# A change to a kernel

A Trainium2 kernel in raw Bass. Each change is traced through the code before it is run; then its result is given, and at the end why.

## The inputs

From the reference program:

~~~python
kernel_name = 'mk_vit_tower_d1_tok_img512_r4_83a207'
~~~

The reference program's inputs, by name, type and shape:

~~~text
x: float32 [64, 3, 112, 112]
L0_tok_W_patch: float32 [768, 128]
L0_tok_b_patch: float32 [128]
L0_tok_pos_embed: float32 [1, 49, 128]
L0_tok_W_coord: float32 [128, 8]
L0_tok_b_coord: float32 [8]
L0_tok_W_spinor: float32 [128, 4]
L0_tok_b_spinor: float32 [4]
L0_tok_W_embed: float32 [8, 128]
L0_tok_b_embed: float32 [128]
L0_tok_ln_gamma: float32 [128]
L0_tok_ln_beta: float32 [128]
L0_tok_W_out: float32 [128, 128]
L0_tok_b_out: float32 [128]
L0_attn_Lambda_re: float32 [128, 64]
L0_attn_Lambda_im: float32 [128, 64]
L0_attn_P: float32 [128, 64, 2]
L0_attn_B: float32 [128, 64, 2]
L0_attn_C: float32 [128, 64, 2]
L0_attn_D: float32 [128]
L0_attn_log_step: float32 [128]
L0_ffn_gate_w: float32 [8, 128]
L0_ffn_gate_b: float32 [8]
L0_ffn_sw1: float32 [2, 512, 128]
L0_ffn_sb1: float32 [2, 512]
L0_ffn_sw2: float32 [2, 128, 512]
L0_ffn_sb2: float32 [2, 128]
L0_ffn_rw1: float32 [8, 512, 128]
L0_ffn_rb1: float32 [8, 512]
L0_ffn_rw2: float32 [8, 128, 512]
L0_ffn_rb2: float32 [8, 128]
~~~

## The kernel

This version passes the check below. Parts that the changes do not touch are left out, as marked.

~~~python
from contextlib import ExitStack
import concourse.bass as bass
from concourse import mybir
F32 = mybir.dt.float32
F32R = mybir.dt.float32r
ALU = mybir.AluOpType
ACT = mybir.ActivationFunctionType
AX = mybir.AxisListType
B, C, IMG, P = 64, 3, 112, 16
NH = IMG // P
L = NH * NH
D = 128
DC, DS = 8, 4
N = 64
F = 512
FO = F // 128
NS, E = 2, 8
NX = NS + E
T = B * L
PAIR = 2 * L
NPAIR = B // 2
GP = 4
GT = GP * PAIR
NG = T // GT
TILES = 4
TI = B // TILES
TR = TI * NH
HR = TR // 2
KT = C * 2
HP = D // 2
CH = HP // TILES
CONV_H = 16
W_CONV = 2 * NX - D // CONV_H
W_OUT = 3
LN_EPS = 1e-5
KIND = 8
V_BPATCH, V_GAMMA, V_BETA, V_RB2 = 0, 1, 2, 3
V_SB2 = V_RB2 + E
V_B1 = V_SB2 + NS
NV = V_B1 + NX * FO
def tower(nc, x, W_patch, b_patch, pos_embed, W_coord, b_coord, W_spinor, b_spinor, W_embed, b_embed,
# ... lines 42 to 44 left out
    with ctx:
        base = (nc.sbuf_base + 31) // 32 * 32
        end = {}
        def place(name, shape, region, dt=F32):
            size = 4
            for n in shape[1:]:
                size *= n
            at = end[region]
            end[region] = (at + size + 31) // 32 * 32
            return nc.alloc_sbuf_tensor_at(name, shape, dt, offset=at)
        def region(name, start, size):
            end[name] = start
            return start + size
        def sem(name):
            return ctx.enter_context(nc.semaphore(name))
        at = base
        SA, SB_, SC, SH = 4 * F * NX * 4, PAIR * D * 4, 2 * NX * F * 4, NPAIR * D * 4
        region("w", at, SA); at = region("a", at, SA)
        region("y", at, SB_); region("cw", at + 2 * T * 4, 0); region("gt", at + 2 * T * 4 + E * GT * 4, 0); region("b1", at, 0); at = region("b", at, SB_)
        region("su", at, SC); region("cv", at, 0); region("st", at, SC); at = region("g", at, SC)
        at = region("h", at, SH)
# ... lines 66 to 69 left out
        patchT = place("patchT", [128, KT, NH, TR], "a")
        xT = [place(f"xT{i}", [D, GT], "a") for i in range(2)]
        xtok = [place(f"xtok{i}", [PAIR, GP, D], "a") for i in range(2)]
        xe = xtok
        xnT = [place(f"xnT{i}", [D, GT], "a") for i in range(2)]
        vrows = place("vrows", [NV, D], "su")
        prow = place("prow", [L, D], "su")
# ... lines 77 to 95 left out
        w1l = place("w1l", [D, NX, F], "w", F32R)
        w2h = place("w2h", [128, NX, FO, D], "w", F32R)
        w2l = place("w2l", [128, NX, FO, D], "w", F32R)
        Tt = place("Tt", [PAIR, PAIR, D], "b")
        yh = place("yh", [D, T], "y", F32R)
        yl = place("yl", [D, T], "y", F32R)
        cwb = place("cwb", [128, E, GT], "cw")
        yt = place("yt", [PAIR, GP, D], "gt")
        y32 = place("y32", [D, GT], "gt")
        lg = place("lg", [PAIR, GP, E], "gt")
        pr = place("pr", [PAIR, GP, E], "gt")
# ... lines 107 to 113 left out
        VR = place("VR", [128, HP, 2 * KIND], "b1")
        VQ = place("VQ", [128, HP, 2 * KIND], "b1")
        bT = place("bT", [128, CH, L], "b1")
        dT = place("dT", [128, CH, L], "b1")
        end["kt"] = end["b1"]
        kt = place("kt", [L, 12, D], "kt")
        RT = place("RT", [128, CH, L], "b1")
        QT = place("QT", [128, CH, L], "b1")
        Vr = place("Vr", [128, HP, KIND], "su")
        Vq = place("Vq", [128, HP, KIND], "su")
        prod = place("prod", [128, 14, HP], "su")
        par = place("par", [128, 8, HP], "b1")
        skip = place("skip", [L, D], "b1")
        assert end["b1"] <= end["b"] - SB_ // 2, (end["b1"], end["b"])
        raw1 = place("raw1", [128, NX * FO, D], "st")
        raw2 = place("raw2", [D, NX, F], "st")
        cv = [place(f"cv{i}", [128, 4 * PAIR], "cv") for i in range(2)]
        gf = [place(f"gf{i}", [128, FO, GT], "g") for i in range(2)]
        gh = [place(f"gh{i}", [128, FO, GT], "g", F32R) for i in range(2)]
        gl = [place(f"gl{i}", [128, FO, GT], "g", F32R) for i in range(2)]
        h = place("h", [PAIR, NPAIR, D], "h")
        u = place("u", [PAIR, NPAIR, D], "u")
        acc = place("acc", [D, GT], "o")
        tmp = [place(f"tmp{i}", [D, GT], "o") for i in range(2)]
        osb = place("osb", [PAIR, GP, D], "o")
        ident = place("ident", [128, 128], "k")
# ... lines 140 to 143 left out
        gwT = place("gwT", [D, E], "k")
        vcol = place("vcol", [D, NV], "k")
        posb = place("posb", [D, L], "k")
        sb2s = place("sb2s", [D, 1], "k")
# ... lines 148 to 168 left out
        kpad = nc.dram_tensor("kpad", [2 * L, D], F32).ap()
        cwd = nc.dram_tensor("cwd", [NG, GP, E, PAIR], F32).ap()
        bank = [ctx.enter_context(nc.psum_tensor(f"bank{i}", [128, 512], F32)) for i in range(8)]
# ... lines 172 to 195 left out
        gate_done, lg_ready, exp_ready, cw_ready, cw_T, cwT_ready = (sem(n) for n in ("gate_done", "lg_ready", "exp_ready", "cw_ready", "cw_T", "cwT_ready"))
        up_done, act_done, split_done, down_done = sem("up_done"), sem("act_done"), sem("split_done"), sem("down_done")
        scaled, added, out_T, out_ready = sem("scaled"), sem("added"), sem("out_T"), sem("out_ready")
        block = ctx.enter_context(nc.Block())
        def weights(i, w1, w2):
            return w1[:, i, :] if i < NX else w2[:, i - NX, :, :].rearrange("p o d -> p (o d)")
        def pairs(k, half):
            return bass.ds(2 * GP * k + GP * half, GP)
        @block.sync
        def _(sp_):
            def load_x(k, c):
                src = x[bass.ds(TI * k, TI), c].rearrange("b (p i) w -> b p (i w)", p=NH)
                sp_.dma_start(Xc[c][:, :], src).then_inc(ld_x[c], 16)
# ... lines 209 to 218 left out
            sp_.wait_ge(st_zero, 16)
            for dst, src in ((raw1[:, 0:NS * FO, :], sw1), (raw1[:, NS * FO:NX * FO, :], rw1)):
                sp_.dma_start(dst, src.rearrange("e (o p) d -> p (e o) d", p=128)).then_inc(ld_raw, 16)
            for dst, src in ((raw2[:, 0:NS, :], sw2), (raw2[:, NS:NX, :], rw2)):
                sp_.dma_start(dst, src.rearrange("e d f -> d e f")).then_inc(ld_raw, 16)
            sp_.wait_ge(st_zero, 16)
            def zero_block(b):
                dst = Tt[(1 - b) * L:(2 - b) * L, b * L:(b + 1) * L, :].rearrange("m l h -> m (l h)")
                sp_.dma_start(dst, kpad[L:2 * L, :].rearrange("l h -> (l h)").unsqueeze(0).broadcast_to([L, L * D])).then_inc(ld_toep, 16)
# ... lines 228 to 236 left out
            def routing(c, first):
                sp_.wait_ge(cwT_ready, c + 1)
                sp_.dma_start(cwd[bass.ds(c, 1)].rearrange("c g e t -> (c g e) t"), cwT[:, :]).then_inc(st_cw, 16)
                sp_.wait_ge(st_cw, 16 * (c + 1))
                for e in range(E):
                    if not first:
                        sp_.wait_ge(scaled, 9 * (c - 1) + e + 2)
                    src = cwd[bass.ds(c, 1), :, e, :].broadcast_to([128, GP, PAIR])
                    sp_.dma_start(cwb[:, e, :].rearrange("p (g t) -> p g t", g=GP), src).then_inc(ld_cw[e], 16)
            def store(c):
                sp_.wait_ge(out_ready, c + 1)
                dst = out.rearrange("b l d -> (b l) d")[bass.ds(GT * c, GT), :].rearrange("(p i) d -> i p d", p=GP)
                sp_.dma_start(dst, osb[:, :, :]).then_inc(st_out, 16)
            routing(0, True)
# ... lines 251 to 253 left out
            store(NG - 1)
            sp_.wait_ge(st_out, 16 * NG)
        @block.gpsimd
        def _(pool):
            nc.gpsimd.memset(skip[:, :], 0.0)
            nc.gpsimd.memset(zeros[:, :], 0.0).then_inc(zero_ready, 1)
            nc.gpsimd.memset(VR[:, :, :], 0.0)
            nc.gpsimd.memset(VQ[:, :, :], 0.0).then_inc(v_zeroed, 1)
            for e in range(E):
                nc.gpsimd.memset(rev[:, e:e + 1], float(E - e))
            nc.gpsimd.memset(none[:, :], 0.0)
            nc.gpsimd.memset(eps[:, :], LN_EPS)
            nc.gpsimd.memset(mhalf[:, :], -0.5).then_inc(pool_const, 1)
            pool.wait_ge(pool_const, 1)
            def inv_std(i, n):
                nc.gpsimd.tensor_tensor(rstd[i][:, 0:n], mv[i][:, 0:n, 1], eps[:, 0:n], ALU.add)
                pool.drain()
                return nc.gpsimd.tensor_tensor(rstd[i][:, 0:n], rstd[i][:, 0:n], mhalf[:, 0:n], ALU.pow)
            for k in range(TILES + 1):
                if k < TILES:
                    pool.wait_ge(rec_ready, k + 1)
                    pool.wait_ge(cauchy_done, k)
                    nc.gpsimd.tensor_tensor(QT[:, :, :], dT[:, :, :], bT[:, :, :], ALU.mult).then_inc(q_ready, 1)
                if k >= 1:
                    pool.wait_ge(stats_ready[1], k)
                    inv_std(1, 2 * GP).then_inc(rstd_ready[1], 1)
                if k < TILES:
                    pool.wait_ge(stats_ready[0], k + 1)
                    inv_std(0, 2 * GP).then_inc(rstd_ready[0], 1)
            def second_norm(c, first):
                pool.wait_ge(stats2, c + 1)
                if not first:
                    pool.wait_ge(y_ready, c)
                inv_std(0, GP)
                pool.drain()
                nc.gpsimd.tensor_tensor(shift[:, :], mv[0][:, 0:GP, 0], rstd[0][:, 0:GP], ALU.mult)
                pool.drain()
                nc.gpsimd.tensor_tensor(shift[:, :], none[:, :], shift[:, :], ALU.subtract).then_inc(rstd2, 1)
            def add_experts(c):
                for e in range(E):
                    pool.wait_ge(scaled, 9 * c + e + 2)
                    nc.gpsimd.tensor_tensor(acc[:, :], acc[:, :], tmp[e % 2][:, :], ALU.add).then_inc(added, 1)
                    pool.drain()
            second_norm(0, True)
            with pool.Fori(0, NG - 1) as c:
                second_norm(c + 1, False)
                add_experts(c)
            add_experts(NG - 1)
        @block.scalar
        def _(act):
            def load(dst, src, s):
                act.dma_start(dst, src).then_inc(s, 16)
            load(ident[:, :], c_ident, ld_par)
            load(lsraw[:, :], log_step.rearrange("(a b) -> a b", b=2), ld_par)
            for dst, src in ((praw, P_), (braw, B_), (craw, C_)):
                load(dst[:, :, :], src.rearrange("(a b) n t -> a (b n) t", b=2), ld_par)
            for dst, src in ((lre, Lambda_re), (lim, Lambda_im)):
                load(dst[:, :], src.rearrange("(a b) n -> a (b n)", b=2), ld_par)
            load(tan2[:, :], c_tan[0:1, :].broadcast_to([128, L]), ld_par)
            load(tcol[:, :], c_tan[1, :].unsqueeze(1), ld_par)
            load(dft[:, :], c_dft, ld_par)
            def rows(v):
                return v.unsqueeze(0)
            for at, src in ((V_BPATCH, rows(b_patch)), (V_GAMMA, rows(ln_gamma)), (V_BETA, rows(ln_beta)), (V_RB2, rb2),
                            (V_SB2, sb2), (V_B1, sb1.rearrange("e (o p) -> (e o) p", p=128)),
                            (V_B1 + NS * FO, rb1.rearrange("e (o p) -> (e o) p", p=128))):
                load(vrows[at:at + src.shape[0], :], src, ld_vec)
            load(prow[:, :], pos_embed[0], ld_vec)
            load(wcrow[:, :], W_coord, ld_vec)
            load(gwrow[:, :], gate_w, ld_vec)
            load(we[:, :], W_embed, ld_vec)
            load(bccol[:, :], b_coord.unsqueeze(1), ld_vec)
            load(Wp[:, :, :], W_patch.rearrange("(t p) d -> p t d", p=128), ld_tok)
            load(wsp[:, :], W_spinor, ld_tok)
            load(wout[:, :], W_out, ld_tok)
            load(brow[:, 0, :], rows(b_embed), ld_tok)
            load(brow[:, 1, :], rows(b_out), ld_tok)
            load(bsp[:, :], rows(b_spinor).broadcast_to([PAIR, DS]), ld_tok)
            load(gbb[:, :], rows(gate_b).broadcast_to([PAIR, E]), ld_tok)
            def copy_patches(k, t):
                for i, (lo, hi) in enumerate(((0, 4), (4, NH))):
                    act.wait_ge(tp_done[i], KT * k + t + 1)
                    nc.scalar.copy(patchT[:, t, lo:hi, :].rearrange("p w r -> p (w r)"),
                                   bank[i][:, 0:(hi - lo) * TR]).then_inc(tp_copied[i], 1)
            def sort_pixels(k, c):
                act.wait_ge(ld_x[c], 16 * (k + 1))
                nc.scalar.copy(Xr[c][:, :, :, :].rearrange("r w i j -> r i w j"),
                               Xc[c][:, :].rearrange("r (i w j) -> r i w j", i=P, w=NH)).then_inc(x_sorted[c], 1)
            def back(k):
                for half in range(2):
                    act.wait_ge(xnT_done[half], k + 1)
                    nc.scalar.activation(xnT[half][:, :], bank[7 - half][:, 0:GT], ACT.Identity, scale=vcol[:, V_GAMMA:V_GAMMA + 1],
                                         bias=vcol[:, V_BETA:V_BETA + 1]).then_inc(xnT_ready[half], 1)
            def back_out(k):
                for half in range(2):
                    act.wait_ge(wout_done[half], k + 1)
                    nc.scalar.copy(h[:, pairs(k, half), :].rearrange("p g d -> p (g d)"), bank[4 + half][0:PAIR, :]).then_inc(h_ready[half], 1)
            def tile(k, first, more):
                for t in range(KT):
                    copy_patches(k, t)
                    if t == 1:
                        act.wait_ge(b_ready, k + 1)
                        nc.scalar.activation(dT[:, :, :], bT[:, :, :], ACT.Square).then_inc(sq_ready, 1)
                    if t == 3 and not first:
                        back(k - 1)
                    if t == 5 and not first:
                        back_out(k - 1)
                    if t % 2 == 1 and more:
                        sort_pixels(k + 1, t // 2)
                for half in range(2):
                    act.wait_ge(a_done[half], k + 1)
                    nc.scalar.copy(xtok[half][:, :, :].rearrange("p g d -> p (g d)"), bank[6 - 4 * half][0:PAIR, :]).then_inc(xtok_ready[half], 1)
                act.wait_ge(cauchy_done, k + 1)
                nc.scalar.copy(kk[:, bass.ds(2 * CH * k, 2 * CH), :].rearrange("p c v -> p (c v)"),
                               bank[3][0:L, 0:2 * CH * KIND]).then_inc(kk_ready, 1)
            for c in range(C):
                sort_pixels(0, c)
            act.wait_ge(ls_T, 1)
            nc.scalar.activation(s2[:, :], bank[4][:, 0:HP], ACT.Exp, scale=-1.0).then_inc(s2_ready, 1)
            tile(0, True, True)
            with act.Fori(1, TILES - 1) as k:
                tile(k, False, True)
            tile(TILES - 1, False, False)
            def high_weights(lo, hi):
                for i in range(lo, hi):
                    act.wait_ge(w_T, i + 1)
                    nc.scalar.copy(weights(i, w1h, w2h), bank[i % 3][:, :]).then_inc(w_hi, 1)
            high_weights(0, W_OUT)
            act.wait_ge(k_T, 1)
            nc.scalar.copy(ksb[:, :], bank[3][0:L, 384:512]).then_inc(k_ready, 1)
            back(TILES - 1)
            back_out(TILES - 1)
            high_weights(W_OUT, NX)
            act.wait_ge(u_ready[0], TILES)
            act.wait_ge(u_ready[1], TILES)
            high_weights(NX, W_CONV)
            for i in range(D // CONV_H):
                act.wait_ge(conv_done, i + 1)
                if i >= 2:
                    act.wait_ge(conv_T, i - 1)
                nc.scalar.copy(cv[i % 2][:, :], bank[3 + 4 * (i % 2)][:, 0:4 * PAIR]).then_inc(conv_copied, 1)
                high_weights(W_CONV + i, W_CONV + i + 1)
            def norm(c, first):
                act.wait_ge(rstd2, c + 1)
                for g in range(GP):
                    last = nc.scalar.activation(yt[:, g, :], h[:, GP * c + g, :], ACT.Identity,
                                                scale=rstd[0][:, g:g + 1], bias=shift[:, g:g + 1])
                last.then_inc(y_ready, 1)
            def high_y(c, first):
                act.wait_ge(y_T, c + 1)
                if not first:
                    act.wait_ge(gate_done, c)
                    act.wait_ge(yl_ready, c)
                nc.scalar.copy(y32[:, :], bank[7][:, 0:GT])
                nc.scalar.copy(yh[:, bass.ds(GT * c, GT)], bank[7][:, 0:GT]).then_inc(yh_ready, 1)
            def exps(c):
                act.wait_ge(lg_ready, c + 1)
                nc.scalar.activation(pr[:, :, :], lg[:, :, :], ACT.Exp).then_inc(exp_ready, 1)
            def chunk(c, first, last):
                for e in range(NX):
                    if e == 4 and not last:
                        norm(c + 1, False)
                    if e == 6 and not last:
                        high_y(c + 1, False)
                    if e == 8 and not last:
                        exps(c + 1)
                    for o in range(FO):
                        act.wait_ge(up_done, FO * NX * c + FO * e + o + 1)
                        if o == 0 and not (first and e < 2):
                            act.wait_ge(split_done, 2 * (NX * c + e - 1))
                        nc.scalar.activation(gf[e % 2][:, o, :], bank[o][:, 0:GT], ACT.Gelu,
                                             bias=vcol[:, V_B1 + FO * e + o:V_B1 + FO * e + o + 1]).then_inc(act_done, 1)
            norm(0, True)
            high_y(0, True)
            exps(0)
            chunk(0, True, False)
            with act.Fori(1, NG - 1) as c:
                chunk(c, False, False)
            chunk(NG - 1, False, True)
        @block.vector
        def _(dve):
            V = nc.vector
            dve.wait_ge(ld_par, 16 * 10)
            V.tensor_copy(lsrep[:, :, :], lsraw[:, :].unsqueeze(2).broadcast_to([HP, 2, N])).then_inc(lsrep_ready, 1)
            dve.wait_ge(par_T, 1)
            V.tensor_copy(par[:, :, :].rearrange("p a b -> p (a b)"), bank[3][:, :])
            dve.drain()
            Pr, Pi, Br, Bi, Cr, Ci, Lr, Li = (par[:, i, :] for i in range(8))
            V.tensor_scalar(a1[:, :], Lr, -1.0, 1e-4, ALU.mult, ALU.max)
            products = [(Cr, Br), (Ci, Bi), (Cr, Bi), (Ci, Br), (Cr, Pr), (Ci, Pi), (Cr, Pi), (Ci, Pr),
                        (Pr, Br), (Pi, Bi), (Pr, Bi), (Pi, Br), (Pr, Pr), (Pi, Pi)]
            for i, (p, q) in enumerate(products):
                V.tensor_tensor(prod[:, i, :], p, q, ALU.mult)
            V.memset(Vr[:, :, KIND - 1], 0.0)
            dve.drain()
            V.tensor_tensor(a2[:, :], a1[:, :], a1[:, :], ALU.mult)
            for i in range(7):
                V.tensor_tensor(Vr[:, :, i], prod[:, 2 * i, :], prod[:, 2 * i + 1, :], ALU.subtract if i in (1, 3, 5) else ALU.add)
            dve.drain()
            V.tensor_copy(Vq[:, :, 0:KIND:2], Vr[:, :, 1:KIND:2])
            V.tensor_scalar(Vq[:, :, 1:KIND:2], Vr[:, :, 0:KIND:2], -1.0, None, ALU.mult)
            dve.drain()
            dve.wait_ge(v_zeroed, 1)
            for b in range(2):
                rows_ = slice(64 * b, 64 * b + 64)
                V.tensor_copy(VR[rows_, :, KIND * b:KIND * (b + 1)], Vr[rows_, :, :])
                V.tensor_copy(VQ[rows_, :, KIND * b:KIND * (b + 1)], Vq[rows_, :, :])
            dve.wait_ge(vec_T, 1)
            dve.wait_ge(ld_vec, 16 * 12)
            V.tensor_copy(vcol[:, :], bank[5][:, 0:NV])
            V.tensor_copy(wcT[:, :], bank[5][0:DC, 128:256])
            V.tensor_copy(gwT[:, :], bank[5][:, 256:256 + E]).then_inc(wcT_ready, 1)
            dve.drain()
            V.tensor_scalar(posb[:, :], bank[5][:, 64:64 + L], vcol[:, V_BPATCH:V_BPATCH + 1], None, ALU.add)
            V.tensor_tensor(sb2s[:, :], vcol[:, V_SB2:V_SB2 + 1], vcol[:, V_SB2 + 1:V_SB2 + 2], ALU.add)
            dve.wait_ge(wce_T, 1)
            dve.wait_ge(ld_tok, 16 * 7)
            V.tensor_copy(wce[:, :], bank[6][:, 0:D])
            V.memset(ones[:, :].bitcast(F32), 1.0)
            V.tensor_tensor(brow[:, 0, :], brow[:, 0, :], bank[6][0:1, D:2 * D], ALU.add).then_inc(tok_const, 1)
            dve.drain()
            V.tensor_copy(bhi[:, :, :], brow[:, :, :])
            dve.drain()
            V.tensor_tensor(blo[:, :, :], brow[:, :, :], bhi[:, :, :].bitcast(F32), ALU.subtract).then_inc(bias_ready, 1)
            dve.wait_ge(s2_ready, 1)
            dve.wait_ge(pool_const, 1)
            dve.drain()
            def over_l(v, k):
                return v[:, bass.ds(CH * k, CH)].unsqueeze(2).broadcast_to([128, CH, L])
            def cauchy_b(k):
                if not isinstance(k, int) or k > 0:
                    dve.wait_ge(q_ready, k)
                V.tensor_tensor(bT[:, :, :], over_l(s2, k), tan2[:, :].unsqueeze(1).broadcast_to([128, CH, L]), ALU.mult)
                dve.drain()
                V.tensor_tensor(bT[:, :, :], bT[:, :, :], over_l(par[:, 7, :], k), ALU.subtract).then_inc(b_ready, 1)
            def cauchy_r(k, first):
                dve.wait_ge(sq_ready, k + 1)
                V.tensor_tensor(dT[:, :, :], dT[:, :, :], over_l(a2, k), ALU.add)
                dve.drain()
                V.reciprocal(dT[:, :, :], dT[:, :, :]).then_inc(rec_ready, 1)
                dve.drain()
                if not first:
                    dve.wait_ge(cauchy_done, k)
                V.tensor_tensor(RT[:, :, :], dT[:, :, :], over_l(a1, k), ALU.mult).then_inc(r_ready, 1)
            def token_stats(i, at, src):
                for g in range(GP):
                    V.bn_stats(st[i][:, at + g, :], src(g))
                dve.drain()
                for g in range(GP):
                    last = V.bn_aggr(mv[i][:, at + g, :], st[i][:, at + g, :])
                return last
            def evacuate_x(k, half, first):
                dve.wait_ge(proj_done[half], k + 1)
                if not first:
                    dve.wait_ge(a_done[half], k)
                V.tensor_tensor(xT[half][:, :].rearrange("p (b h w) -> p b h w", b=HR // NH, h=NH),
                                bank[2 + half][:, 0:GT].rearrange("p (w b h) -> p b h w", w=NH, h=NH),
                                posb[:, :].rearrange("p (h w) -> p h w", h=NH).unsqueeze(1).broadcast_to([D, HR // NH, NH, NH]),
                                ALU.add).then_inc(xT_ready[half], 1)
            def spinors(k):
                dve.wait_ge(a_done[1], k + 1)
                V.tensor_tensor(sp[:, :, :], bank[7][0:PAIR, GT:GT + 2 * GP * DS].rearrange("p (g s) -> p g s", s=DS),
                                bsp[:, :].unsqueeze(1).broadcast_to([PAIR, 2 * GP, DS]), ALU.add)
                dve.drain()
                V.tensor_tensor(sp[:, :, :], sp[:, :, :], sp[:, :, :], ALU.mult)
                dve.drain()
                V.tensor_reduce(k0[:, :], sp[:, :, :], AX.X, ALU.add)
                dve.drain()
            def enhance(k, half):
                dve.wait_ge(xtok_ready[half], k + 1)
                for g in range(GP):
                    last = V.scalar_tensor_tensor(xe[half][:, g, :], bank[4 + half][0:PAIR, g * D:(g + 1) * D],
                                                  k0[:, GP * half + g:GP * half + g + 1], xtok[half][:, g, :], ALU.mult, ALU.add)
                last.then_inc(xtok_used[half], 1)
                dve.drain()
                last = token_stats(0, GP * half, lambda g: xe[half][:, g, :])
                if half == 1:
                    last.then_inc(stats_ready[0], 1)
            def first_norm(k):
                dve.wait_ge(rstd_ready[0], k + 1)
                for half in range(2):
                    for g in range(GP):
                        n = GP * half + g
                        last = V.tensor_scalar(xe[half][:, g, :], xe[half][:, g, :], mv[0][:, n, 0:1], rstd[0][:, n:n + 1],
                                               ALU.subtract, ALU.mult)
                    last.then_inc(xn_ready[half], 1)
            def output_stats(k):
                for half in range(2):
                    dve.wait_ge(h_ready[half], k + 1)
                    last = token_stats(1, GP * half, lambda g: h[:, 2 * GP * k + GP * half + g, :])
                last.then_inc(stats_ready[1], 1)
            def conv_input(k):
                dve.wait_ge(rstd_ready[1], k + 1)
                for half in range(2):
                    for g in range(GP):
                        n = GP * half + g
                        p = 2 * GP * k + n
                        last = V.tensor_scalar(u[:, p, :], h[:, p, :], mv[1][:, n, 0:1], rstd[1][:, n:n + 1], ALU.subtract, ALU.mult)
                    last.then_inc(u_ready[half], 1)
            def at_roots():
                dve.wait_ge(kk_ready, TILES)
                r00, i00, r01, i01, r10, i10, r11, i11 = (kk[:, :, i] for i in range(KIND))
                t = [kt[:, i, :] for i in range(12)]
                def tt(o, a, b, op):
                    V.tensor_tensor(t[o], a, b, op)
                tt(0, r01, r10, ALU.mult); tt(1, i01, i10, ALU.mult); tt(2, r01, i10, ALU.mult); tt(3, i01, r10, ALU.mult)
                V.tensor_scalar(t[4], r11, 1.0, None, ALU.add); tt(5, i11, i11, ALU.mult)
                dve.drain()
                tt(6, t[0], t[1], ALU.subtract); tt(7, t[2], t[3], ALU.add); tt(8, t[4], t[4], ALU.mult)
                dve.drain()
                tt(8, t[8], t[5], ALU.add); tt(0, t[6], t[4], ALU.mult); tt(1, t[7], i11, ALU.mult)
                tt(2, t[7], t[4], ALU.mult); tt(3, t[6], i11, ALU.mult)
                dve.drain()
                V.reciprocal(t[8], t[8]); tt(0, t[0], t[1], ALU.add); tt(2, t[2], t[3], ALU.subtract)
                dve.drain()
                tt(0, t[0], t[8], ALU.mult); tt(2, t[2], t[8], ALU.mult)
                dve.drain()
                tt(0, r00, t[0], ALU.subtract); tt(2, i00, t[2], ALU.subtract)
                dve.drain()
                V.tensor_scalar(t[1], t[2], tcol[:, 0:1], None, ALU.mult); V.tensor_scalar(t[3], t[0], tcol[:, 0:1], None, ALU.mult)
                dve.drain()
                tt(10, t[0], t[1], ALU.subtract)
                V.tensor_tensor(t[11], t[2], t[3], ALU.add).then_inc(at_ready, 1)
            def low_weights(lo, hi):
                for i in range(lo, hi):
                    dve.wait_ge(w_hi, i + 1)
                    V.tensor_tensor(weights(i, w1l, w2l), bank[i % 3][:, :], weights(i, w1h, w2h).bitcast(F32),
                                    ALU.subtract).then_inc(w_lo, 1)
            def tile(k, first, more):
                if not first:
                    first_norm(k - 1)
                cauchy_r(k, first)
                if not first:
                    output_stats(k - 1)
                for half in range(2):
                    evacuate_x(k, half, first)
                spinors(k)
                for half in range(2):
                    enhance(k, half)
                if more:
                    cauchy_b(k + 1)
                if not more:
                    at_roots()
                    first_norm(k)
                    low_weights(0, W_OUT)
                if not first:
                    conv_input(k - 1)
                dve.drain()
            cauchy_b(0)
            tile(0, True, True)
            with dve.Fori(1, TILES - 1) as k:
                tile(k, False, True)
            tile(TILES - 1, False, False)
            output_stats(TILES - 1)
            low_weights(W_OUT, W_OUT + 3)
            conv_input(TILES - 1)
            low_weights(W_OUT + 3, W_CONV)
            for i in range(D // CONV_H):
                low_weights(W_CONV + i, W_CONV + i + 1)
                dve.wait_ge(conv_T, i + 1)
                part = h[:, :, i * CONV_H:(i + 1) * CONV_H]
                V.tensor_tensor(part, part, bank[4 + i % 3][0:PAIR, :].rearrange("p (c g) -> p g c", c=CONV_H),
                                ALU.add).then_inc(conv_read, 1)
            dve.drain()
            def second_stats(c, first):
                if not first:
                    dve.wait_ge(y_ready, c)
                token_stats(0, 0, lambda g: h[:, GP * c + g, :]).then_inc(stats2, 1)
            def low_y(c):
                dve.wait_ge(yh_ready, c + 1)
                span = bass.ds(GT * c, GT)
                V.tensor_tensor(yl[:, span], y32[:, :], yh[:, span].bitcast(F32), ALU.subtract).then_inc(yl_ready, 1)
            def split(c, e, first):
                for p in range(2):
                    dve.wait_ge(act_done, FO * NX * c + FO * e + 2 * p + 2)
                    if p == 0 and not (first and e < 2):
                        dve.wait_ge(down_done, NX * c + e - 1)
                    span = slice(2 * p, 2 * p + 2)
                    V.tensor_copy(gh[e % 2][:, span, :], gf[e % 2][:, span, :])
                    dve.drain()
                    V.tensor_tensor(gl[e % 2][:, span, :], gf[e % 2][:, span, :], gh[e % 2][:, span, :].bitcast(F32),
                                    ALU.subtract).then_inc(split_done, 1)
            def wide(v):
                return v[:, :].unsqueeze(2).broadcast_to([PAIR, GP, E])
            def gate_logits(c):
                dve.wait_ge(gate_done, c + 1)
                V.tensor_tensor(lg[:, :, :], bank[7][0:PAIR, 0:GP * E].rearrange("p (g e) -> p g e", e=E),
                                gbb[:, :].unsqueeze(1).broadcast_to([PAIR, GP, E]), ALU.add)
                dve.drain()
                V.tensor_reduce(red[:, :], lg[:, :, :], AX.X, ALU.max)
                dve.drain()
                V.tensor_tensor(lg[:, :, :], lg[:, :, :], wide(red), ALU.subtract).then_inc(lg_ready, 1)
            def highest(n, src):
                V.tensor_reduce(red[:, :], src[:, :, :], AX.X, ALU.max)
                dve.drain()
                V.tensor_tensor(eq[:, :, :], src[:, :, :], wide(red), ALU.is_equal)
                dve.drain()
                V.tensor_tensor(rank[:, :, :], eq[:, :, :], rev[:, :].unsqueeze(1).broadcast_to([PAIR, GP, E]), ALU.mult)
                dve.drain()
                V.tensor_reduce(red[:, :], rank[:, :, :], AX.X, ALU.max)
                dve.drain()
                V.tensor_tensor(hot[n][:, :, :], rank[:, :, :], wide(red), ALU.is_equal)
                dve.drain()
            def gate_probs(c):
                dve.wait_ge(exp_ready, c + 1)
                V.tensor_reduce(red[:, :], pr[:, :, :], AX.X, ALU.add)
                dve.drain()
                V.reciprocal(red[:, :], red[:, :])
                dve.drain()
                V.tensor_tensor(pr[:, :, :], pr[:, :, :], wide(red), ALU.mult)
                dve.drain()
                highest(0, pr)
            def gate_weights(c):
                V.scalar_tensor_tensor(lg[:, :, :], hot[0][:, :, :], -2.0, pr[:, :, :], ALU.mult, ALU.add)
                dve.drain()
                highest(1, lg)
                V.tensor_tensor(eq[:, :, :], hot[0][:, :, :], hot[1][:, :, :], ALU.add)
                dve.drain()
                V.tensor_tensor(cw[:, :, :], eq[:, :, :], pr[:, :, :], ALU.mult).then_inc(cw_ready, 1)
            def gate_rows(c, first):
                dve.wait_ge(cw_T, c + 1)
                if not first:
                    dve.wait_ge(st_cw, 16 * c)
                V.tensor_copy(cwT[:, :], bank[7][0:GP * E, 0:PAIR]).then_inc(cwT_ready, 1)
            def combine(c, unit, first):
                src = bank[4 + unit % 3][:, 0:GT]
                dve.wait_ge(down_done, NX * c + unit + 2)
                if unit == 0:
                    if not first:
                        dve.wait_ge(out_T, c)
                    V.tensor_scalar(acc[:, :], src, sb2s[:, 0:1], None, ALU.add).then_inc(scaled, 1)
                    return
                e = unit - 1
                dve.wait_ge(ld_cw[e], 16 * (c + 1))
                if not (first and e < 2):
                    dve.wait_ge(added, E * c + e - 1)
                V.scalar_tensor_tensor(tmp[e % 2][:, :], src, vcol[:, V_RB2 + e:V_RB2 + e + 1], cwb[:, e, :],
                                       ALU.add, ALU.mult).then_inc(scaled, 1)
            def output(c, first):
                dve.wait_ge(out_T, c + 1)
                if not first:
                    dve.wait_ge(st_out, 16 * c)
                V.tensor_tensor(osb[:, :, :], bank[7][0:PAIR, :].rearrange("p (g d) -> p g d", g=GP),
                                h[:, bass.ds(GP * c, GP), :], ALU.add).then_inc(out_ready, 1)
            def chunk(c, first, second, last):
                for e in range(NX):
                    split(c, e, first)
                    if e == 0 and first:
                        gate_probs(0)
                        gate_weights(0)
                    if e == 1 and first:
                        gate_rows(0, True)
                    if e == 0 and not first:
                        combine(c - 1, NX - 2, second)
                    if e == 2 and not first:
                        output(c - 1, second)
                    if e >= 2:
                        combine(c, e - 2, first)
                    if not last:
                        if e == 1:
                            second_stats(c + 1, False)
                        if e == 5:
                            low_y(c + 1)
                        if e == 6:
                            gate_logits(c + 1)
                        if e == 7:
                            gate_probs(c + 1)
                        if e == 8:
                            gate_weights(c + 1)
                        if e == 9:
                            gate_rows(c + 1, False)
            second_stats(0, True)
            low_y(0)
            gate_logits(0)
            chunk(0, True, False, False)
            chunk(1, False, True, False)
            with dve.Fori(2, NG - 1) as c:
                chunk(c, False, False, False)
            chunk(NG - 1, False, False, True)
            combine(NG - 1, NX - 2, False)
            output(NG - 1, False)
        @block.tensor
        def _(pe):
            MM, TP = nc.tensor.matmul, nc.tensor.transpose
            def to_columns(dst, src):
                rows_ = src.shape[0]
                return TP(dst, src, ident[0:rows_, 0:rows_])
            pe.wait_ge(ld_par, 16 * 10)
            for i, src in enumerate((praw[:, :, 0], praw[:, :, 1], braw[:, :, 0], braw[:, :, 1], craw[:, :, 0], craw[:, :, 1],
                                     lre[:, :], lim[:, :])):
                last = to_columns(bank[3][:, i * HP:(i + 1) * HP], src)
            last.then_inc(par_T, 1)
            pe.wait_ge(lsrep_ready, 1)
            to_columns(bank[4][:, 0:HP], lsrep[:, :, :].rearrange("p b n -> p (b n)")).then_inc(ls_T, 1)
            pe.wait_ge(ld_vec, 16 * 12)
            to_columns(bank[5][:, 0:NV], vrows[:, :])
            to_columns(bank[5][:, 64:64 + L], prow[:, :])
            to_columns(bank[5][0:DC, 128:256], wcrow[:, :])
            to_columns(bank[5][:, 256:256 + E], gwrow[:, :]).then_inc(vec_T, 1)
            def transpose_patches(k, t, first):
                c, top = t // 2, t % 2
                if top == 0:
                    pe.wait_ge(x_sorted[c], k + 1)
                src = Xr[c][:, :, top * 8:top * 8 + 8, :].rearrange("r w i j -> r w (i j)")
                for i, (lo, hi) in enumerate(((0, 4), (4, NH))):
                    if not (first and t == 0):
                        pe.wait_ge(tp_copied[i], KT * k + t)
                    for w in range(lo, hi):
                        last = to_columns(bank[i][:, (w - lo) * TR:(w - lo + 1) * TR], src[:, w, :])
                    last.then_inc(tp_done[i], 1)
            def project(k, t, first):
                for i in range(2):
                    pe.wait_ge(tp_copied[i], KT * k + t + 1)
                if t == 0 and not first:
                    pe.wait_ge(xtok_ready[1], k)
                    pe.wait_ge(kk_ready, k)
                for half in range(2):
                    last = MM(bank[2 + half][:, 0:GT], Wp[:, t, :], patchT[:, t, :, half * HR:(half + 1) * HR],
                              start=t == 0, stop=t == KT - 1)
                    if t == KT - 1:
                        last.then_inc(proj_done[half], 1)
            def add_bias(dst, i):
                for n, part in enumerate((bhi, blo)):
                    MM(dst[0:PAIR, :], ones[:, :], part[:, i, :].unsqueeze(1).broadcast_to([1, GP, D]), start=n == 0, stop=False)
            def embed(k, half, first):
                pe.wait_ge(xT_ready[half], k + 1)
                if not first:
                    pe.wait_ge(h_ready[half], k)
                    pe.wait_ge(xnT_ready[half], k)
                add_bias(bank[4 + half], 0)
                for g in range(GP):
                    tok = xT[half][:, g * PAIR:(g + 1) * PAIR]
                    MM(bank[4 + half][0:PAIR, g * D:(g + 1) * D], tok, wce[:, :], start=False, stop=g == GP - 1)
                    at = GT + DS * (GP * half + g)
                    MM(bank[7][0:PAIR, at:at + DS], tok, wsp[:, :], start=True, stop=True)
                    last = TP(bank[6 - 4 * half][0:PAIR, g * D:(g + 1) * D], tok, ident[:, :])
                last.then_inc(a_done[half], 1)
            def cauchy(k):
                pe.wait_ge(r_ready, k + 1)
                pe.wait_ge(q_ready, k + 1)
                for i in range(CH):
                    dst = bank[3][0:L, i * 2 * KIND:(i + 1) * 2 * KIND]
                    p = CH * k + i
                    MM(dst, RT[:, i, :], VR[:, p, :], start=True, stop=False)
                    last = MM(dst, QT[:, i, :], VQ[:, p, :], start=False, stop=True)
                last.then_inc(cauchy_done, 1)
            def transpose_norm(k, half):
                pe.wait_ge(xn_ready[half], k + 1)
                if half == 1:
                    pe.wait_ge(xtok_ready[0], k + 1)
                for g in range(GP):
                    last = to_columns(bank[7 - half][:, g * PAIR:(g + 1) * PAIR], xe[half][:, g, :])
                last.then_inc(xnT_done[half], 1)
            def project_out(k, half):
                pe.wait_ge(xnT_ready[half], k + 1)
                pe.wait_ge(xtok_used[half], k + 1)
                add_bias(bank[4 + half], 1)
                for g in range(GP):
                    last = MM(bank[4 + half][0:PAIR, g * D:(g + 1) * D], xnT[half][:, g * PAIR:(g + 1) * PAIR], wout[:, :],
                              start=False, stop=g == GP - 1)
                last.then_inc(wout_done[half], 1)
# ... lines 815 to 840 left out
            def transpose_weights(lo, hi):
                for i in range(lo, hi):
                    if i >= 3:
                        pe.wait_ge(w_lo, i - 2)
                    for o in range(FO):
                        src = raw1[:, i * FO + o, :] if i < NX else raw2[:, i - NX, o * 128:(o + 1) * 128]
                        last = to_columns(bank[i % 3][:, o * 128:(o + 1) * 128], src)
                    last.then_inc(w_T, 1)
            def convolve(i):
                if i >= 2:
                    pe.wait_ge(conv_copied, i - 1)
                for c in range(CONV_H):
                    slot, quarter = c // 4, c % 4
                    last = MM(bank[3 + 4 * (i % 2)][quarter * NPAIR:(quarter + 1) * NPAIR, slot * PAIR:(slot + 1) * PAIR],
                              u[:, :, i * CONV_H + c], Tt[:, :, i * CONV_H + c], start=True, stop=True,
                              tile_position=(0, quarter * NPAIR))
                last.then_inc(conv_done, 1)
            def transpose_conv(i):
                pe.wait_ge(conv_copied, i + 1)
                if i >= 3:
                    pe.wait_ge(conv_read, i - 2)
                for slot in range(4):
                    last = to_columns(bank[4 + i % 3][0:PAIR, slot * 128:(slot + 1) * 128], cv[i % 2][:, slot * PAIR:(slot + 1) * PAIR])
                last.then_inc(conv_T, 1)
# ... lines 865 to 888 left out
            def transpose_y(c, first):
                pe.wait_ge(y_ready, c + 1)
                if first:
                    pe.wait_ge(conv_read, D // CONV_H)
                for g in range(GP):
                    last = to_columns(bank[7][:, g * PAIR:(g + 1) * PAIR], yt[:, g, :])
                last.then_inc(y_T, 1)
            def gate(c):
                pe.wait_ge(yh_ready, c + 1)
                for g in range(GP):
                    last = MM(bank[7][0:PAIR, g * E:(g + 1) * E], y32[:, g * PAIR:(g + 1) * PAIR], gwT[:, :], start=True, stop=True)
                last.then_inc(gate_done, 1)
            def transpose_cw(c):
                pe.wait_ge(cw_ready, c + 1)
                to_columns(bank[7][0:GP * E, 0:PAIR], cw[:, :, :].rearrange("p g e -> p (g e)")).then_inc(cw_T, 1)
            def three(dst, hi_w, lo_w, hi_x, lo_x, start, stop):
                MM(dst, hi_w, hi_x, start=start, stop=False)
                MM(dst, hi_w, lo_x, start=False, stop=False)
                return MM(dst, lo_w, hi_x, start=False, stop=stop)
            def up(c, e, first):
                tok = bass.ds(GT * c, GT)
                for o in range(FO):
                    if not (first and e == 0):
                        pe.wait_ge(act_done, FO * (NX * c + e - 1) + o + 1)
                    blk = slice(o * 128, (o + 1) * 128)
                    three(bank[o][:, 0:GT], w1h[:, e, blk], w1l[:, e, blk], yh[:, tok], yl[:, tok], True, True).then_inc(up_done, 1)
            def down(c, e, first):
                unit = max(e - 1, 0)
                if e != 1 and not (first and unit < 3):
                    pe.wait_ge(scaled, 9 * c + unit - 2)
                for o in range(FO):
                    if o % 2 == 0:
                        pe.wait_ge(split_done, 2 * (NX * c + e) + o // 2 + 1)
                    last = three(bank[4 + unit % 3][:, 0:GT], w2h[:, e, o, :], w2l[:, e, o, :], gh[e % 2][:, o, :], gl[e % 2][:, o, :],
                                 o == 0 and e != 1, o == FO - 1 and e != 0)
                last.then_inc(down_done, 1)
            def output(c, last):
                pe.wait_ge(added, E * (c + 1))
                if not last:
                    pe.wait_ge(cwT_ready, c + 2)
                for g in range(GP):
                    last = TP(bank[7][0:PAIR, g * D:(g + 1) * D], acc[:, g * PAIR:(g + 1) * PAIR], ident[:, :])
                last.then_inc(out_T, 1)
# ... lines 932 to 961 left out
_INS = ["x", "L0_tok_W_patch", "L0_tok_b_patch", "L0_tok_pos_embed", "L0_tok_W_coord", "L0_tok_b_coord",
# ... lines 963 to 967 left out
def kernel(**inputs):
# ... lines 969 to 986 left out
    for name, a in arrays.items():
        args.append(nc.dram_tensor(name, a.shape, _mybir.dt.from_np(a.dtype), kind="ExternalInput").ap())
    args.append(nc.dram_tensor("out", (B, L, D), _mybir.dt.float32, kind="ExternalOutput").ap())
# ... lines 990 to 993 left out
~~~

## The check

Each version is built for the chip and then run in the instruction-level simulator with its race detector on. The run must end, and the outputs must be finite and agree with the reference within bounds. A version can fail by a data race, a semaphore race, a deadlock, NaN or inf, wrong values, a read of memory that it has not written, or a refusal by the build. The simulator fills memory that was never written with NaN and refuses most reads of bytes that still belong to an earlier tile.

## Change 1, to the kernel above

~~~diff
--- before.py
+++ after.py
@@ -421,8 +421,11 @@
                         act.wait_ge(up_done, FO * NX * c + FO * e + o + 1)
                         if o == 0 and not (first and e < 2):
                             act.wait_ge(split_done, 2 * (NX * c + e - 1))
-                        nc.scalar.activation(gf[e % 2][:, o, :], bank[o][:, 0:GT], ACT.Gelu,
-                                             bias=vcol[:, V_B1 + FO * e + o:V_B1 + FO * e + o + 1]).then_inc(act_done, 1)
+                        b1 = vcol[:, V_B1 + FO * e + o:V_B1 + FO * e + o + 1]
+                        last = nc.scalar.activation(gf[e % 2][:, o, :], bank[o][:, 0:GT], ACT.Gelu, bias=b1)
+                        if o == FO - 1:
+                            last = nc.scalar.activation(gh[e % 2][:, o, :], bank[o][:, 0:GT], ACT.Gelu, bias=b1)
+                        last.then_inc(act_done, 1)
             norm(0, True)
             high_y(0, True)
             exps(0)
@@ -629,7 +632,8 @@
                     if p == 0 and not (first and e < 2):
                         dve.wait_ge(down_done, NX * c + e - 1)
                     span = slice(2 * p, 2 * p + 2)
-                    V.tensor_copy(gh[e % 2][:, span, :], gf[e % 2][:, span, :])
+                    own = slice(2 * p, 2 * p + 2 - p)
+                    V.tensor_copy(gh[e % 2][:, own, :], gf[e % 2][:, own, :])
                     dve.drain()
                     V.tensor_tensor(gl[e % 2][:, span, :], gf[e % 2][:, span, :], gh[e % 2][:, span, :].bitcast(F32),
                                     ALU.subtract).then_inc(split_done, 1)
~~~

### Trace

1. Hunk one (ACT `chunk`): the bias slice gets the name `b1`. At `o == FO - 1` a second Gelu of `bank[3][:, 0:GT]` goes to `gh[e % 2][:, 3, :]` (F32R), and `act_done` moves onto it. Hunk two (DVE `split`): `own = slice(2 * p, 2 * p + 2 - p)` limits the copy into `gh`; the subtraction into `gl` keeps `span`.

2. Slices. p=0: `own` = 0:2, `span` = 0:2. p=1: `own` = 2:3, `span` = 2:4. DVE therefore writes columns 0, 1, 2 and ACT writes 3. All four are written each unit, with no column written twice.

3. Count of `act_done`. For o=0..2 `last` is the gf activation; for o=3 it is the gh one. That is one increment per o, four per unit, 40 per chunk. At c=0, e=0 the values are 1, 2, 3, 4; at c=1, e=5 they are 61..64. `split` waits at FO*NX*c+FO*e+2 and +4, giving 62 and 64 there. The constants still fit.

4. Does increment 4 also cover the write of `gf[..., 3, :]`, which now has no increment? The Trainium skill (PSUM page) calls the ScalarE queue strict FIFO, and the increment sits on the later engine instruction. `norm` publishes four activations through `last` in the same form. The two new neighbours write different tensors and both only read bank 3, so neither needs the other's result.

5. Bank 3. Both reads follow `act.wait_ge(up_done, ... + o + 1)`. The next `up` into bank 3 waits `act_done >= FO*(NX*c+e-1)+4`, which now fires after the second read. For c=0, e=1 the value is 4. No PE write can meet the extra read.

6. DVE read of ACT's gh column: at p=1 the wait for +4 precedes the subtraction. PE's `down` reads o=3 after `split_done >= 2*(NX*c+e)+2`, posted by that subtraction, so ACT → DVE → PE is a chain. The `dve.drain()` still covers DVE's own column 2.

7. Overwrite against DVE: gh[e%2] column 3 was last read by DVE in split(e-2). ACT at o=0 waits `split_done >= 2*(NX*c+e-1)`: c=0, e=2 gives 2, so both halves of unit 0 are done. c=1, e=0 gives 18, units 0..8, and the same buffer was last used by unit 8. c=3, e=9 gives 76, units 0..37; the prior user is 37. Closed.

8. Overwrite against PE: `down` of unit e-2 reads that same column as moving operand. DVE has `down_done >= NX*c+e-1`, but the new ACT write comes before it and has no such wait; `split_done` only shows the data was handed to PE. What remains is `up_done` of (c,e,3). If PE issues down(e-2) before up(e), that increment follows down(e-2), since the TensorE page states that matmuls start and complete in program order.

9. The PE loop interleaving `up` and `down` is left out. Printed evidence: DVE does split(e), then `combine(c, e - 2)`, which waits `down_done >= NX*c + e`, meaning down(e-1). With PE order up(0), up(1), down(0), up(2), down(1), this fits: down(1) comes right after up(2). For e=2, ACT's fourth wait is `up_done >= 12`, posted after down(0). At c=1, e=0, up(10) follows down(8). An order with up(e) ahead of down(e-2) would let ACT overwrite live data; the printed waits do not exclude it, but DVE would stall at each combine. The one-unit lag is the likely reading, not a proven one.

10. First trip: e=0 and e=1 at c=0 have no prior expert users. ACT reaches them after `norm(0)`, whose rstd2 chain follows `second_stats`, itself behind the convolution additions on DVE, and PE waited `conv_read` 8 times in `transpose_y`. Any earlier tenant of that region read by the convolution is finished. `gh` was already placed, so no space changes.

11. Values and legality: ScalarE may read PSUM and write SBUF. An F32R output from ACT already appears in `high_y` for `yh`. The same input, bias and function give the same fp32 result before rounding, so gf - gh is the rounding residue as before. The bias column V_B1+FO*e+3 is unchanged.

12. Weighing: counts, bank reuse and DVE handover close. The riskiest access is ACT's write of `gh[e % 2][:, 3, :]` against `down` of unit e-2, held by `act.wait_ge(up_done, ...)` together with PE's program order, part of which is unseen. A pass is forecast; if that order differs, a data race on gh would come first.

Verdict before the run: it passes the check (chance of passing: 83 in 100).

### Result

The version deadlocked.

~~~text
DeadlockException: Deadlock detected!
simulate(): machine quiescent with 14 timeline(s) still parked — deadlock:
  The program has branches, so an instruction said to be still to come may never run.
  Core 0: PE is stuck at I-3613 (Matmult, kernel.py:744): y_ready (Sem187) is 1 and must be >= 2. Everything found on this core that adds to it has run; ACT I-765 (Activation, kernel.py:399) is the last in program order.
  Core 0: PL is stuck at I-418 (TensorTensor, kernel.py:295): scaled (Sem201) is 3 and must be >= 4. DVE I-1859 (TensorScalarPtr, kernel.py:694) would add 1, but comes 1 instruction after I-1858, where DVE is stuck; 32 more instructions would add to it.
  Core 0: DVE is stuck at I-1858 (EventSemaphore, just before kernel.py:694): down_done (Sem200) is 4 and must be >= 5. PE I-3631 (Matmult, kernel.py:911) would add 1, but comes 16 instructions after I-3613, where PE is stuck; 25 more instructions would add to it.
  Core 0: ACT is stuck at I-830 (EventSemaphore, just before kernel.py:425): up_done (Sem197) is 24 
~~~

## Trying a fix

PE waits in `transpose_y(1)` for `y_ready` 2; it is 1, from `norm(0)`. DVE's `combine(0, 3)` waits for `down_done` 5, which PE adds only later, and PL waits for that unit's `scaled` 4. ACT's line is cut after `up_done` 24; unit 6 needs 25, so ACT has passed e == 4 without `norm(1)`. The cause is a name: ACT's `chunk(c, first, last)` has a parameter `last`, and the change assigns `last = nc.scalar.activation(...)` inside it. From unit 0 on it holds an instruction, so `not last` is false and `norm`, `high_y` and `exps` of the next chunk are never emitted. The repair needs another name for the instruction. PE's `output` also reuses `last`, but only after its test.

~~~diff
--- before.py
+++ after.py
@@ -423,8 +423,8 @@
                             act.wait_ge(split_done, 2 * (NX * c + e - 1))
                         b1 = vcol[:, V_B1 + FO * e + o:V_B1 + FO * e + o + 1]
-                        last = nc.scalar.activation(gf[e % 2][:, o, :], bank[o][:, 0:GT], ACT.Gelu, bias=b1)
+                        gelu = nc.scalar.activation(gf[e % 2][:, o, :], bank[o][:, 0:GT], ACT.Gelu, bias=b1)
                         if o == FO - 1:
-                            last = nc.scalar.activation(gh[e % 2][:, o, :], bank[o][:, 0:GT], ACT.Gelu, bias=b1)
-                        last.then_inc(act_done, 1)
+                            gelu = nc.scalar.activation(gh[e % 2][:, o, :], bank[o][:, 0:GT], ACT.Gelu, bias=b1)
+                        gelu.then_inc(act_done, 1)
             norm(0, True)
             high_y(0, True)
~~~

With `gelu` as the name, `last` stays the caller's flag, so units 4, 6 and 8 emit `norm`, `high_y` and `exps` again. Counts and space do not change. The hidden risk is ACT's write of `gh` against `down(e - 2)`. The message places `down(4)` after `transpose_y(1)`, with `up_done` at 24 and `down_done` at 4, which fits a one-unit lag: `up(e)` then likely follows `down(e - 2)` on PE, and its `up_done` guards that write. A pass is likely. Chance of passing: 91 in 100.

The patched version passed the check.

The run confirms the rename: with `last` left as the caller's flag, the calls in `chunk` are emitted again. It cures the fault, adds no wait and gives up no part of the change. The patched version was not run on a chip. That `up(e)` follows `down(e - 2)` on PE, which guards `gh`, was in the forecast a guess at left-out lines; the pass fits it without showing them.

## Why change 1 failed

The deciding rule is Python name scope, read from the code: a builder's parameter that is assigned in its body keeps the new value for every later test, here while the kernel is being built. Before the change nothing in ACT's `chunk` assigned `last`, so the three `not last` tests saw what the caller passed. A chip would hang too (not run): the increment is absent from the program, and the Trainium skill's page on debugging hangs lists unsatisfiable semaphore waits as a cause.

The trace in hindsight. Step 3 missed the fault. Its count of `act_done` is right, but it takes the name `last` as free. Step 4 then leaned on `norm`, whose `last` is local to a function with no such parameter. No step visited the three `not last` tests in the loop being edited, so step 12's "counts, bank reuse and DVE handover close" left out `y_ready`. Following the printed signature `chunk(c, first, last)` through e=0 to e=4 of `chunk(0, True, False)` shows the flag overwritten before its first test.

Step 10 says that PE "waited `conv_read` 8 times"; it is one wait for the value `D // CONV_H`, which is 8.

The possible `gh` race of steps 8 and 9 is not what failed. The patched version has the same writes and passed, and the failed run's counts fit the one-unit lag read there.

To carry over. When an edit to a kernel builder assigns a new local name, check it against the enclosing function's parameters and other locals, and against every use of that name that runs after the assignment. In a loop that includes uses written above it, as here. An overwritten flag can drop whole calls and the increments inside them.
